# A change to a kernel

A Trainium2 kernel in raw Bass. Each change is traced through the code before it is run; then its result is given, and at the end why.

## The inputs

The reference program's inputs, by name, type and shape:

~~~text
x: float32 [32, 32, 512]
ctx_1024: float32 [32, 257, 512]
L0_xattn_Wq: float32 [512, 512]
L0_xattn_bq: float32 [512]
L0_xattn_Wk: float32 [512, 512]
L0_xattn_bk: float32 [512]
L0_xattn_Wv: float32 [512, 512]
L0_xattn_bv: float32 [512]
L0_xattn_Wo: float32 [512, 512]
L0_xattn_bo: float32 [512]
L0_attn_Wqkv: float32 [512, 512]
L0_attn_temp: float32 [16, 1]
L0_attn_Wout: float32 [512, 512]
L0_attn_bout: float32 [512]
L0_ffn_q_w: float32 [1024, 512]
L0_ffn_k_w: float32 [1024, 512]
L0_ffn_v_w: float32 [64, 512, 128]
L0_ffn_o_w: float32 [64, 128, 512]
L0_ffn_sel_v_w: float32 [64, 512]
L0_ffn_sel_o_w: float32 [64, 512]
L0_ffn_route_scale: float32 [1]
~~~

## The kernel

This version passes the check below. Parts that the changes do not touch are left out, as marked.

~~~python
from contextlib import ExitStack
import concourse.bass as bass
from concourse import mybir
F32 = mybir.dt.float32
F16 = mybir.dt.float16
ALU = mybir.AluOpType
ACT = mybir.ActivationFunctionType
AX = mybir.AxisListType
P = 128
B, T, D = 32, 32, 512
N = B * T
KD = D // P
NT = N // P
HALF = N // 2
TH = NT // 2
BH = B // 2
XH, XD = 16, 32
HJ = XH // KD
FH, E = 8, 8
EC = E // 2
WSCALE = 64.0
ASCALE = 16.0
MASKED = -1.0e30
LN_EPS = 1e-5
SLOTS = 4
UNITS = 4 * TH
ACC, SPLIT, TURN = 4, 2, 2
ACC_BODY = 4 + 2 * NT + NT
def spread(ticks, filler, first=0, last=None):
    last = len(ticks) if last is None else min(last, len(ticks))
    out, done = [], 0
    for n, tick in enumerate(ticks):
        out += tick
        due = len(filler) if n >= last - 1 else len(filler) * max(0, n + 1 - first) // (last - first)
        out += filler[done:due]
        done = max(done, due)
    return out
def norm_steps(ln, f):
    out = [("var", ln, f), ("rstd", ln, f)]
    return out + [("norm", ln, f, t) for t in range(TH)]
def attention_ticks():
    ticks = []
    for n in range(2 * UNITS + 9):
        tick = []
        def at(lag):
            return (n - lag) // UNITS, (n - lag) % UNITS
        def within(lag):
            return lag <= n < 2 * UNITS + lag
        if within(0):
            tick.append(("s", *at(0)))
        if within(1):
            tick.append(("e", *at(1)))
        if within(4) and n % 2 == 1:
            tick.append(("pv", at(4)[0], at(4)[1] // 2))
        if within(2):
            tick.append(("p", *at(2)))
        if within(6) and (n - 6) % 4 == 3:
            tick.append(("at", at(6)[0], at(6)[1] // 4))
        if within(8) and (n - 8) % 4 == 3:
            tick.append(("wo", at(8)[0], at(8)[1] // 4))
        ticks.append(tick)
    return ticks
def mix_steps(f):
    out = norm_steps(1, f)
    for c in range(KD):
        out.append(("w", f, c))
        if c >= 1:
            out.append(("nsum", f, c - 1))
    out += [("nsum", f, KD - 1), ("inv", f)]
    out += [("bias", 1, f, t) for t in range(TH)]
    out += [("lg", f), ("pi", f), ("pb", f, 0), ("pb", f, 1), ("ps", f), ("pb", f, 2), ("pb", f, 3), ("coef", f)] + [("z", f, c) for c in range(KD)] + [("zlow", f, c) for c in range(KD)]
    out += [("wout", f, t) for t in range(TH)]
    return out
def route_steps(f):
    return norm_steps(2, f) + [("gl", f, t) for t in range(TH)] + [("route", f), ("go", f)]
def head0_steps():
    first = [("gate0", 0), ("qk0", 0), ("qk0", 2)] + [("xv0", c * NT + t) for c in range(2) for t in range(TH)]
    rest = [("gate0", 1), ("qk0", 1), ("qk0", 3), ("hs", 0)]
    rest += [("xv0", TH), ("hs", 1), ("xv0", TH + 1), ("xv0", TH + 2), ("he", 0), ("xv0", TH + 3), ("he", 1)]
    rest += [("xv0", NT + TH), ("hp", 0), ("xv0", NT + TH + 1), ("hp", 1), ("hc", 0)]
    rest += [("xv0", NT + TH + 2), ("xv0", NT + TH + 3), ("hc", 1)]
    return first, rest
def front_order():
    out = [("split", "ctx0"), ("split", "wk")] + [("k", 0, c) for c in range(KD)]
    out += [("var", 0, 0), ("rstd", 0, 0), ("split", "wv")]
    out += [("v", 0, t) for t in range(TH)]
    out += norm_steps(0, 0)[2:] + [("split", "wq"), ("split", "ctx1")]
    out += [("bias", 0, 0, t) for t in range(TH)]
    out += [("q", 0, c) for c in range(KD)]
    ticks = attention_ticks()
    kv1 = [("k", 1, c) for c in range(KD)] + [("v", 1, t) for t in range(TH)]
    ln1 = norm_steps(0, 1) + [("bias", 0, 1, t) for t in range(TH)]
    early = [("split", "wo")] + kv1 + ln1 + [("q", 1, c) for c in range(KD)] + [("split", "wqkv"), ("split", "wout")]
    mix0 = [("spread",)] + mix_steps(0)
    cut = UNITS + 9
    out += spread(ticks[:UNITS], early)
    out += spread(ticks[UNITS:cut], [])
    out += spread(ticks[cut:], mix0[:MIX_CUT])
    first, rest = head0_steps()
    chain0 = mix0[MIX_CUT:] + [("split", "sel")] + route_steps(0) + [("ew", 0)]
    chain1 = mix_steps(1)
    out += spread([[x] for x in chain0], chain1[:CHAIN_CUT])
    out += spread([[x] for x in chain1[CHAIN_CUT:] + route_steps(1)], first, 0, FILL_END)
    return place_lows(out) + rest
def place_lows(steps):
    out, pending, age = [], [], 0
    for x in steps:
        if pending and (age >= 3 or x[0] in ("q", "w", "gl", "wo", "qk0", "xv0")):
            out.append(pending.pop())
        out.append(x)
        age += 1
        if x[0] in ("norm", "at"):
            out += pending
            pending, age = [("low", *((f"x{x[1] + 1}", *x[2:]) if x[0] == "norm" else x))], 0
    return out + pending
MIX_CUT, CHAIN_CUT, FILL_END = 17, 22, 40
FRONT = front_order()
_ACC = [x for x in FRONT if x[0] in ("k", "v", "q", "s", "pv", "wo", "w", "lg", "ps", "pb", "wout", "gl", "qk0", "xv0")]
_SPLIT = [(f"x{x[1] + 1}", *x[2:]) if x[0] == "norm" else x for x in FRONT if x[0] in ("norm", "at")]
_TURN = [x for x in FRONT if x[0] in ("p", "pi", "go")]
ACC_AT = {k: n for n, k in enumerate(_ACC)}
SPLIT_AT = {k: n for n, k in enumerate(_SPLIT)}
TURN_AT = {k: n for n, k in enumerate(_TURN)}
NORM_AT = {x[1:]: n for n, x in enumerate(y for y in FRONT if y[0] == "norm")}
RSTD_AT = {x[1:]: n for n, x in enumerate(y for y in FRONT if y[0] == "rstd")}
VAR_AT = {x[1:]: n for n, x in enumerate(y for y in FRONT if y[0] == "var")}
assert len(_SPLIT) % SPLIT == 0 and len(_TURN) % TURN == 0 and ACC_BODY % ACC == 0
def acc_at(kind, h, n):
    off = {"qk": 0, "xv": 4, "out": 4 + 2 * NT}[kind] + n
    if kind == "out":
        h = h + 1
        if isinstance(h, int) and h == FH:
            return len(_ACC) + (FH - 1) * ACC_BODY + n
    elif isinstance(h, int) and h == 0:
        return ACC_AT[kind + "0", n]
    return h * ACC_BODY + (len(_ACC) - ACC_BODY + off)
def acc_bank(kind, n):
    off = {"qk": 0, "xv": 4, "out": 4 + 2 * NT}[kind] + n
    return (len(_ACC) + off) % ACC
def split_at(h, f):
    return h * 2 + (len(_SPLIT) + f)
def turn_at(kind, h, f):
    return h * 4 + (len(_TURN) + {"p": 0, "ctx": 2}[kind] + f)
def perceiver_kernel(nc, x, ctx_t, wk, wv, wq, wo, wqkv_t, wout_t, sel_v_t, sel_o_t,
                     qk_t, v_w, o_w, bq, bk, bv, bo, bout, temp, route_scale, out, gate_dram):
    ctx = ExitStack()
    with ctx:
        def sb(name, shape, dt=F32):
            return ctx.enter_context(nc.sbuf_tensor(name, shape, dt))
        def sem(name):
            return ctx.enter_context(nc.semaphore(name))
        KB = 256
# ... lines 153 to 162 left out
        xres = sb("xres", [P, NT, D])
        xt_split = sb("xt_split", [P, 16 * KB])
        xn = sb("xn", [P, 2, D])
        bo_row = sb("bo_row", [P, D])
        ident = sb("ident", [P, P])
        mask_causal = sb("mask_causal", [P, P])
        mask_batch = sb("mask_batch", [P, P])
        head_sum = sb("head_sum", [P, KD, XH])
        bias_cols = sb("bias_cols", [P, 2, KD])
        temp_row = sb("temp_row", [P, XH])
        rs_col = sb("rs_col", [P, 1])
        ramp = sb("ramp", [P, E])
        stats = sb("stats", [P, 2, TH, 6])
        mv = sb("mv", [P, 2, TH, 2])
        var = sb("var", [P, 2, TH])
        rstd = sb("rstd", [P, 2, TH])
        nw = sb("nw", [P, 2, TH])
        lsum = sb("lsum", [P, 2, 2, TH])
        pi_sum = sb("pi_sum", [XH, 2, BH])
        bv_row = sb("bv_row", [P, D])
        smax = sb("smax", [P, SLOTS, 4])
        ssum = sb("ssum", [P, 2, 4])
        rinv = sb("rinv", [P, 2, 8])
        gsm = sb("gsm", [P, 5, TH * 2 * FH])
        bsm = sb("bsm", [P, 2, 4, KD, BH])
        gate_h = sb("gate_h", [P, NT, E])
        def half_view(region, off, shape, names, **kw):
            size = 1
            for s in shape:
                size *= s
            return region[:, off * KB:].bitcast(F16)[:, 0:size].rearrange(names, **kw)
        def words(region, off, size):
            return region[:, off:off + size]
# ... lines 196 to 209 left out
        def slots(region, n):
            return ([words(region, 2 * KB * s, D) for s in range(2)]
                    + [words(r_stage, (4 * n + 2 * s) * KB, D) for s in range(2)])
# ... lines 213 to 233 left out
        psum = [ctx.enter_context(nc.psum_tensor(f"bank{i}", [P, 512], F32)) for i in range(8)]
        def accb(n):
            return psum[n % ACC]
        def splitb(n):
            return psum[ACC + n % SPLIT]
        def turnb(n):
            return psum[ACC + SPLIT + n % TURN]
        SPLITS = ["ctx0", "wk", "wv", "ctx1", "wq", "wo", "wqkv", "wout", "sel"]
        POOL_SPLITS = ["wo", "wqkv", "wout", "sel"]
# ... lines 243 to 251 left out
        split_ready, split_hi, split_free = sem("split_ready"), sem("split_hi"), sem("split_free")
# ... lines 253 to 256 left out
        var_ready, std_ready, xn_ready = sem("var_ready"), sem("std_ready"), sem("xn_ready")
        rstd_ready = sem("rstd_ready")
# ... lines 259 to 269 left out
        def split_operands(name):
            if name == "ctx0" or name == "ctx1":
                f = int(name[3])
                n = slice(f * HALF, (f + 1) * HALF)
                return ctx_stage[:, :, n], [c[:, :, n] for c in ctx_hl], 1.0, ld_ctx[f], 16
            i = ["wk", "wv", "wq", "wo", "wqkv", "wout", "sel"].index(name)
            if name == "sel":
                return sel_stage, sel_hl, WSCALE, ld_w[6], 32
            src = wstage4[i if i < 4 else i - 2]
            return src, w_hl[i if i < 4 else i - 4], WSCALE, ld_w[i], 16
        block = ctx.enter_context(nc.Block())
        @block.sync
        def _(sp):
            ctx_v = ctx_t.rearrange("(k p) n -> p k n", p=P)
            def weight(w):
                return w.rearrange("(k p) n -> p k n", p=P)
# ... lines 286 to 288 left out
            sp.dma_start(ctx_stage[:, :, HALF:N], ctx_v[:, :, HALF:N]).then_inc(ld_ctx[1], 16)
            sp.dma_start(wstage4[3], weight(wo)).then_inc(ld_w[3], 16)
            sp.wait_ge(w_lo["wq"], 1)
            sp.dma_start(wstage4[2], weight(wqkv_t)).then_inc(ld_w[4], 16)
            sp.wait_ge(w_lo["wo"], 1)
            sp.dma_start(wstage4[3], weight(wout_t)).then_inc(ld_w[5], 16)
            sp.wait_ge(bias_added[0], NT)
            sp.dma_start(bo_row[:, :], bout.partition_broadcast(P)).then_inc(ld_bout, 16)
            sp.wait_ge(split_ready, SPLIT_AT["at", 1, TH - 1] + 1)
            sp.dma_start(sel_stage[:, :, 0:FH * E], weight(sel_v_t)).then_inc(ld_w[6], 16)
            sp.dma_start(sel_stage[:, :, FH * E:P], weight(sel_o_t)).then_inc(ld_w[6], 16)
# ... lines 300 to 323 left out
            for t in range(NT):
                sp.wait_ge(acc_free, acc_at("out", FH - 1, t) + 1)
                sp.dma_start(out_v[t], xres[:, t, :]).then_inc(out_stored, 16)
            sp.wait_ge(out_stored, 16 * NT)
        @block.gpsimd
        def _(pool):
            steps = [0]
            def link(ins):
                steps[0] += 1
                ins.then_inc(pool_step, 1)
                pool.wait_ge(pool_step, steps[0])
            def select(view, pattern, base, mult, op, fill):
                return pool.affine_select(out=view, in_=view, pattern=pattern, compare_op=op, fill=fill,
                                          base=base, channel_multiplier=mult)
# ... lines 338 to 340 left out
            link(select(ident[:, :], [[-1, P]], 0, 1, ALU.not_equal, 1.0))
            pool.memset(vones[:, :, :, XD:XD + 1], 1.0).then_inc(ones_ready, 1)
            mc = mask_causal[:, :].rearrange("p (b j) -> p b j", b=P // T)
            mb = mask_batch[:, :].rearrange("p (b j) -> p b j", b=P // T)
# ... lines 345 to 349 left out
            link(select(head_sum[:, :, :], [[P, KD], [-XD, XH]], 0, 1, ALU.is_ge, 0.0))
            link(select(head_sum[:, :, :], [[-P, KD], [XD, XH]], XD - 1, -1, ALU.is_ge, 0.0))
            for e in range(E):
                last = pool.memset(ramp[:, e:e + 1], float(E - e))
            link(last)
            pool.wait_ge(ld_bias, 16 * 4)
            pool.tensor_tensor(head_sum[:, :, :], head_sum[:, :, :],
                               temp_row[:, :].unsqueeze(1).broadcast_to([P, KD, XH]), ALU.mult)\
                .then_inc(consts_ready, 1)
            def low(name):
                if name not in POOL_SPLITS:
                    return
                src, hl, scale, load, count = split_operands(name)
                pool.wait_ge(w_scaled, POOL_SPLITS.index(name) + 1)
                pool.tensor_tensor(hl[1], src, hl[0], ALU.subtract).then_inc(w_lo[name], 1)
            def norm(ln, f, t):
                n = NORM_AT[ln, f, t]
                pool.wait_ge(rstd_ready, RSTD_AT[ln, f] + 1)
                if n >= 2:
                    o = next(k for k, v in NORM_AT.items() if v == n - 2)
                    pool.wait_ge(split_ready, SPLIT_AT[f"x{o[0] + 1}", o[1], o[2]] + 1)
                pool.tensor_scalar(xn[:, n % 2, :], xres[:, f * TH + t, :], mv[:, f, t, 0:1], rstd[:, f, t:t + 1],
                                   ALU.subtract, ALU.mult).then_inc(xn_ready, 1)
            def bias(block_n, f, t):
                pool.wait_ge([ld_bo, ld_bout][block_n], 16)
                pool.wait_ge(xn_ready, NORM_AT[block_n, f, t] + 1)
                pool.tensor_tensor(xres[:, f * TH + t, :], xres[:, f * TH + t, :], bo_row[:, :], ALU.add)\
                    .then_inc(bias_added[block_n], 1)
            def subtract_max(count, slot):
                pool.wait_ge(max_ready, count)
                s = sbuf[slot].rearrange("p (c k) -> p c k", c=4)
                pool.tensor_tensor(s, s, smax[:, slot, :].unsqueeze(2).broadcast_to([P, 4, P]),
                                   ALU.subtract).then_inc(sub_ready, 1)
            def heads_rows():
                pool.wait_ge(acc_ready, ACC_AT["s", 0, UNITS - 1] + 1)
                link(pool.memset(head_spread[0:XH], 1.0))
                link(select(head_spread[0:XH], [[P, KD], [1, P]], 0, -XD, ALU.is_ge, 0.0))
                select(head_spread[0:XH], [[-P, KD], [-1, P]], XD - 1, XD, ALU.is_ge, 0.0).then_inc(spread_ready, 1)
            def over_norms(f):
                pool.wait_ge(inv_ready, f + 1)
                for c in range(KD):
                    pool.tensor_tensor(wn2[f][:, c, :].rearrange("p (b n) -> p b n", b=BH),
                                       sqT[f][:, c, :].rearrange("p (b n) -> p b n", b=BH),
                                       bsm[:, f, 0, c, :].unsqueeze(2).broadcast_to([P, BH, T]),
                                       ALU.mult).then_inc(wn2_ready, 1)
            def weigh(f, c):
                pool.wait_ge(coef_ready, f + 1)
                wb = wT[f][:, c, :].rearrange("p (b n) -> p b n", b=BH)
                pool.tensor_tensor(wb, wb, bsm[:, f, 3, c, :].unsqueeze(2).broadcast_to([P, BH, T]),
                                   ALU.mult).then_inc(z_ready, 1)
            def normalise(h, f):
                pool.wait_ge(rsum_ready, h * 2 + (f + 1))
                p = pbuf[f].rearrange("p (c k) -> p c k", c=4)
                pool.tensor_tensor(p, p, ssum[:, f, :].unsqueeze(2).broadcast_to([P, 4, P]),
                                   ALU.mult).then_inc(norm_ready, 1)
            def scores(f, n):
                m = f * UNITS + n
                subtract_max(m + 1, m % SLOTS)
            do = {"split": low, "norm": norm, "bias": bias, "s": scores, "spread": heads_rows, "inv": over_norms,
                  "z": weigh, "hs": lambda f: subtract_max(2 * UNITS + f + 1, f), "he": lambda f: normalise(0, f)}
            for kind, *a in FRONT:
                if kind in do:
                    do[kind](*a)
            with pool.Fori(1, FH) as h:
                for f in range(2):
                    subtract_max(h * 2 + (2 * UNITS + f + 1), f)
                for f in range(2):
                    normalise(h, f)
        @block.scalar
        def _(act):
            act.dma_start(wstage4[0], wk.rearrange("(k p) n -> p k n", p=P)).then_inc(ld_w[0], 16)
            x_v = x.rearrange("(t p) d -> t p d", p=P)
            for t in range(TH):
                act.dma_start(xres[:, t, :], x_v[t]).then_inc(ld_x[t], 16)
            act.dma_start(bias_cols[:, 0, :], bq).then_inc(ld_bias, 16)
            act.dma_start(bias_cols[:, 1, :], bk).then_inc(ld_bias, 16)
# ... lines 426 to 429 left out
            for t in range(TH, NT):
                act.dma_start(xres[:, t, :], x_v[t]).then_inc(ld_x[t], 16)
            def high(name):
                src, hl, scale, load, count = split_operands(name)
                act.wait_ge(load, count)
# ... lines 435 to 438 left out
                if name == "sel":
                    act.wait_ge(acc_ready, ACC_AT["q", 1, KD - 1] + 1)
                act.activation(hl[0], src, ACT.Copy, scale=scale).then_inc(w_hi[name], 1)
                if name in POOL_SPLITS:
                    act.wait_ge(w_hi[name], 1)
                    act.activation(src, src, ACT.Copy, scale=scale).then_inc(w_scaled, 1)
            def high_turned(key, f, a):
                g = SPLIT_AT[key, f, a]
                t = f * TH + a
                act.wait_ge(split_ready, g + 1)
                act.activation(xt_hl[0][:, :, t * P:(t + 1) * P],
                               splitb(g)[:, :].rearrange("p (k n) -> p k n", k=KD), ACT.Copy)\
                    .then_inc(split_hi, 1)
            def std(ln, f):
                act.wait_ge(var_ready, VAR_AT[ln, f] + 1)
                act.activation(rstd[:, f, :], var[:, f, :], ACT.Sqrt).then_inc(std_ready, 1)
            def exp_scores(f, n):
                m = f * UNITS + n
                act.wait_ge(sub_ready, m + 1)
                if m >= SLOTS:
                    act.wait_ge(turn_ready, TURN_AT["p", (m - SLOTS) // UNITS, (m - SLOTS) % UNITS] + 1)
                act.activation(pbuf[m % SLOTS], sbuf[m % SLOTS], ACT.Exp, scale=float(XD) ** -0.5)\
                    .then_inc(exp_ready, 1)
            def take_turned(f, n):
                g = TURN_AT["p", f, n]
                m = f * UNITS + n
                act.wait_ge(turn_ready, g + 1)
                if m >= SLOTS:
                    u = (m - SLOTS) // 2
                    act.wait_ge(acc_ready, ACC_AT["pv", u // (UNITS // 2), u % (UNITS // 2)] + 1)
                act.copy(ptbuf[m % SLOTS], turnb(g)[:, :]).then_inc(turn_free, 1)
            def squares(f, c):
                act.wait_ge(acc_free, ACC_AT["w", f, c] + 1)
                if (f, c) == (1, 0):
                    act.wait_ge(w_lo["wout"], 1)
                act.activation(sqT[f][:, c, :], wT[f][:, c, :], ACT.Square).then_inc(sq_ready, 1)
            def exp_logits(f):
                act.wait_ge(acc_free, ACC_AT["lg", f] + 1)
                act.activation(pi[f], pi[f], ACT.Exp).then_inc(lexp_ready, 1)
            def take_pi(f):
                g = TURN_AT["pi", f]
                act.wait_ge(turn_ready, g + 1)
                act.copy(piT[f][0:XH], turnb(g)[0:XH, :]).then_inc(turn_free, 1)
            def high_z(f, c):
                act.wait_ge(z_ready, f * KD + c + 1)
                act.activation(xt_hl[0][:, c, f * HALF:(f + 1) * HALF], wT[f][:, c, :], ACT.Copy)\
                    .then_inc(z_hi, 1)
            def probabilities(f):
                act.wait_ge(rl_ready, f + 1)
                act.activation(route_buf[1], route_buf[0], ACT.Sigmoid).then_inc(prob_ready, 1)
            def take_gates(f):
                g = TURN_AT["go", f]
                act.wait_ge(w_lo["sel"], 1)
                act.wait_ge(turn_ready, g + 1)
                act.copy(goT[:, f * HALF:(f + 1) * HALF], turnb(g)[0:FH * E, :]).then_inc(turn_free, 1)
            def weights_high(h, part):
                if part == 0:
                    act.wait_ge(ld_qk, h * 16 + 16)
                    act.activation(qk_hl[0], stage_qk.rearrange("p (m k n) -> p m k n", m=2, k=KD), ACT.Copy,
                                   scale=WSCALE).then_inc(vw_hi, 1)
                    return
                act.wait_ge(ld_exp, 16 if isinstance(h, int) and h == 0 else h * 32)
                c = part - 1
                act.activation(v_hl[0][:, c], stage_v[:, c].rearrange("p (k n) -> p k n", k=KD), ACT.Copy,
                               scale=WSCALE).then_inc(vw_hi, 1)
            def out_weights_high(h, hl, c):
                act.wait_ge(ld_exp, h * 32 + 48 if not (isinstance(h, int) and h == FH - 1) else 32 * FH)
                act.activation(hl[0][:, c * EC:(c + 1) * EC],
                               stage_v[:, c].rearrange("p (e n) -> p e n", e=EC), ACT.Copy,
                               scale=WSCALE).then_inc(ow_hi, 1)
            def exp_head(h, f):
                act.wait_ge(sub_ready, h * 2 + (2 * UNITS + f + 1))
                first = isinstance(h, int) and h == 0
                act.wait_ge(turn_ready, TURN_AT["p", 1, UNITS - 1] + 1 if first else turn_at("p", h - 1, f) + 1)
                act.activation(pbuf[f], sbuf[f], ACT.Exp, scale=float(P) ** -0.5).then_inc(exp_ready, 1)
            def take_head(h, f):
                if isinstance(h, int) and h == 0:
                    act.wait_ge(gate_stored, 16)
                act.wait_ge(turn_ready, turn_at("p", h, f) + 1)
                act.copy(ptbuf[f], turnb(f)[:, :]).then_inc(turn_free, 1)
            def take_context(h, f):
                act.wait_ge(turn_ready, turn_at("ctx", h, f) + 1)
                if not (isinstance(h, int) and h == 0):
                    act.wait_ge(prod_ready, h * NT)
                act.copy(ctxT[:, f * HALF:(f + 1) * HALF], turnb(f)[:, :]).then_inc(turn_free, 1)
            def gated_high(h, t):
                act.wait_ge(prod_ready, h * NT + (t + 1))
                if not (isinstance(h, int) and h == 0):
                    act.wait_ge(acc_ready, acc_at("out", h - 1, t) + 1)
                act.activation(gated[0][:, t], prod[t % 2], ACT.Copy).then_inc(gated_hi, 1)
            def gating(h, last=False):
                for t in range(NT):
                    if t % TH == 2 % TH and t < TH:
                        take_context(h, 1)
                    gated_high(h, t)
                    if t == 1:
                        act.wait_ge(acc_ready, acc_at("xv", h, 2 * NT - 1) + 1)
                    if t in (1, 3, 5):
                        if not last:
                            weights_high(h + 1, t // 2)
                        elif t > 1:
                            out_weights_high(h, o_hl_last, t // 2 - 1)
            def step(h, last=False):
                act.wait_ge(acc_ready, acc_at("out", h - 2, NT - 1) + 1)
                for f in range(2):
                    exp_head(h, f)
                for c in range(2):
                    out_weights_high(h - 1, o_hl, c)
                for f in range(2):
                    take_head(h, f)
                take_context(h, 0)
                gating(h, last)
            do = {"split": high, "var": std, "norm": lambda ln, f, t: high_turned(f"x{ln + 1}", f, t),
                  "at": lambda f, t: high_turned("at", f, t), "e": exp_scores, "p": take_turned, "w": squares,
                  "lg": exp_logits, "pi": take_pi, "z": high_z, "route": probabilities, "go": take_gates,
                  "ew": lambda h: [weights_high(h, part) for part in range(3)],
                  "hs": lambda f: exp_head(0, f), "hp": lambda f: take_head(0, f)}
            for kind, *a in FRONT:
                if kind in do:
                    do[kind](*a)
            take_context(0, 0)
            gating(0)
            with act.Fori(1, FH - 1) as h:
                step(h)
            step(FH - 1, last=True)
        @block.vector
        def _(dve):
            steps = [0, None]
            def link(ins):
                steps[0] += 1
                ins.then_inc(dve_step, 1)
                dve.wait_ge(dve_step, steps[0] if steps[1] is None else steps[1] + steps[0])
            def low(name):
                if name in POOL_SPLITS:
                    return
                src, hl, scale, load, count = split_operands(name)
                dve.wait_ge(w_hi[name], 1)
                dve.scalar_tensor_tensor(out=hl[1], in0=src, scalar=scale, in1=hl[0], op0=ALU.mult,
                                         op1=ALU.subtract).then_inc(w_lo[name], 1)
            def low_turned(key, f, a):
                g = SPLIT_AT[key, f, a]
                t = f * TH + a
                dve.wait_ge(split_hi, g + 1)
                dve.tensor_tensor(xt_hl[1][:, :, t * P:(t + 1) * P],
                                  splitb(g)[:, :].rearrange("p (k n) -> p k n", k=KD),
                                  xt_hl[0][:, :, t * P:(t + 1) * P], ALU.subtract).then_inc(split_free, 1)
            def variance(ln, f):
                if ln:
                    dve.wait_ge(xn_ready, NORM_AT[ln - 1, f, TH - 1] + 1)
                    dve.wait_ge(acc_free, ACC_AT[["wo", "wout"][ln - 1], f, TH - 1] + 1)
                for t in range(TH):
                    if ln == 0:
                        dve.wait_ge(ld_x[f * TH + t], 16)
                    last = dve.bn_stats(stats[:, f, t, :], xres[:, f * TH + t, :])
                link(last)
                for t in range(TH):
                    last = dve.bn_aggr(mv[:, f, t, :], stats[:, f, t, :])
                link(last)
                dve.tensor_scalar(var[:, f, :], mv[:, f, :, 1], LN_EPS, None, ALU.add).then_inc(var_ready, 1)
            def inverse_std(ln, f):
                r, n = rstd[:, f, :], nw[:, f, :]
                dve.wait_ge(std_ready, VAR_AT[ln, f] + 1)
                link(dve.reciprocal(r, r))
                link(dve.tensor_tensor(n, r, r, ALU.mult))
                link(dve.tensor_tensor(n, n, var[:, f, :], ALU.mult))
                link(dve.tensor_scalar(n, n, -0.5, 1.5, ALU.mult, ALU.add))
                dve.tensor_tensor(r, r, n, ALU.mult).then_inc(rstd_ready, 1)
            def acc(*key):
                g = ACC_AT[key]
                dve.wait_ge(acc_ready, g + 1)
                return accb(g)
            def keys(f, c):
                if f == c == 0:
                    dve.wait_ge(ld_bias, 64)
                dve.tensor_scalar(kT[f][:, c, :], acc("k", f, c)[:, :], 1.0 / WSCALE,
                                  bias_cols[:, 1, c:c + 1], ALU.mult, ALU.add).then_inc(acc_free, 1)
            def values(f, t):
                if f == t == 0:
                    dve.wait_ge(ld_bv, 16)
                    dve.wait_ge(ones_ready, 1)
                dve.scalar_tensor_tensor(out=vones[:, f * TH + t, :, 0:XD],
                                         in0=acc("v", f, t)[:, :].rearrange("p (h d) -> p h d", h=XH),
                                         scalar=1.0 / WSCALE, in1=bv_row[:, :].rearrange("p (h d) -> p h d", h=XH),
                                         op0=ALU.mult, op1=ALU.add).then_inc(acc_free, 1)
            def queries(f, c):
                dve.tensor_scalar(qT[f][:, c, :], acc("q", f, c)[:, :], 1.0 / WSCALE,
                                  bias_cols[:, 0, c:c + 1], ALU.mult, ALU.add).then_inc(acc_free, 1)
            def mask_and_max(bank, mask, slot, free, freed, exps):
# ... lines 627 to 632 left out
                dve.tensor_reduce(smax[:, slot, :], sbuf[slot].rearrange("p (c k) -> p c k", c=4), AX.X,
                                  ALU.max).then_inc(max_ready, 1)
            def scores(f, n):
                m = f * UNITS + n
                if m == 0:
                    dve.wait_ge(consts_ready, 1)
                mask_and_max(acc("s", f, n), mask_causal, m % SLOTS, acc_free, ACC_AT["s", f, n] + 1,
                             m - SLOTS + 1 if m >= SLOTS else None)
            def attended(f, a):
# ... lines 642 to 645 left out
                if n >= SLOTS and half == 0:
                    dve.wait_ge(split_ready, SPLIT_AT["at", (n - SLOTS) // TH, (n - SLOTS) % TH] + 1)
                r = rinv[:, a % 2, :].rearrange("p (j c) -> p j c", j=2)
                dve.wait_ge(acc_free, ACC_AT["pv", f, a])
                link(dve.reciprocal(r, o[:, :, :, XD]))
                att = attn[n % SLOTS].rearrange("p (c j d) -> p j c d", c=KD, j=HJ)
                for j in range(2):
                    ins = dve.tensor_tensor(att[:, 2 * half + j], o[:, j, :, 0:XD],
                                            r[:, j].unsqueeze(2).broadcast_to([P, KD, XD]), ALU.mult)
                    ins.then_inc(att_ready if j == 0 else acc_free, 1)
            def residual(kind, f, a):
                t = f * TH + a
                dve.wait_ge(bias_added[0 if kind == "wo" else 1], t + 1)
                scale = 1.0 / WSCALE if kind == "wo" else 1.0 / (WSCALE * ASCALE)
                dve.scalar_tensor_tensor(out=xres[:, t, :], in0=acc(kind, f, a)[:, :], scalar=scale,
                                         in1=xres[:, t, :], op0=ALU.mult, op1=ALU.add).then_inc(acc_free, 1)
            def spectrum(f, c):
                dve.tensor_scalar(wT[f][:, c, :], acc("w", f, c)[:, :], 1.0 / WSCALE, None, ALU.mult)\
                    .then_inc(acc_free, 1)
            def squares_sum(f, c):
                dve.wait_ge(sq_ready, f * KD + c + 1)
                link(dve.tensor_reduce(bsm[:, f, 1, c, :], sqT[f][:, c, :].rearrange("p (b n) -> p b n", b=BH),
                                       AX.X, ALU.add))
            def inverse_norms(f):
                link(dve.tensor_scalar(bsm[:, f, 1], bsm[:, f, 1], 1e-24, None, ALU.max))
                dve.reciprocal(bsm[:, f, 0], bsm[:, f, 1]).then_inc(inv_ready, 1)
            def logits(f):
                lg = acc("lg", f)[:, 0:TH * XH].rearrange("p (t h) -> p t h", t=TH)
                link(dve.tensor_reduce(lsum[:, f, 0, :], lg, AX.X, ALU.max))
                dve.tensor_tensor(pi[f], lg, lsum[:, f, 0, :].unsqueeze(2).broadcast_to([P, TH, XH]),
                                  ALU.subtract).then_inc(acc_free, 1)
            def membership(f):
                dve.wait_ge(lexp_ready, f + 1)
# ... lines 679 to 685 left out
            def weighted(f, c):
                b = acc("pb", f, c)
                steps[0] += 1
                dve.tensor_tensor(sqT[f][:, c, :], sqT[f][:, c, :], b[:, :], ALU.mult).then_inc(dve_step, 1)
                dve.tensor_tensor(wT[f][:, c, :], wT[f][:, c, :], b[:, :], ALU.mult).then_inc(acc_free, 1)
                dve.wait_ge(dve_step, steps[0])
                link(dve.tensor_reduce(bsm[:, f, 2, c, :], sqT[f][:, c, :].rearrange("p (b n) -> p b n", b=BH),
                                       AX.X, ALU.add))
            def pi_sums(f):
                b = acc("ps", f)[:, 0:KD * BH].rearrange("p (c b) -> p c b", c=KD)
                dve.tensor_scalar(bsm[:, f, 1], b, 1e-8, None, ALU.add).then_inc(acc_free, 1)
                dve.wait_ge(acc_free, ACC_AT["ps", f] + 1)
                link(dve.reciprocal(bsm[:, f, 0], bsm[:, f, 1]))
            def coefficients(f):
                link(dve.tensor_tensor(bsm[:, f, 2], bsm[:, f, 2], bsm[:, f, 0], ALU.mult))
                link(dve.tensor_scalar(bsm[:, f, 2], bsm[:, f, 2], 1.0, -1.0 / ASCALE, ALU.add, ALU.mult))
                dve.reciprocal(bsm[:, f, 3], bsm[:, f, 2]).then_inc(coef_ready, 1)
            def low_z(f, c):
                n = slice(f * HALF, (f + 1) * HALF)
                dve.wait_ge(z_hi, f * KD + c + 1)
                dve.tensor_tensor(xt_hl[1][:, c, n], wT[f][:, c, :], xt_hl[0][:, c, n], ALU.subtract)\
                    .then_inc(z_lo, 1)
            def router_logits(f, t):
                if f == 1 and t == 0:
                    dve.wait_ge(gates_ready, 1)
                z = route_buf[0].rearrange("p (t g) -> p t g", t=TH)
                dve.tensor_scalar(z[:, t, :], acc("gl", f, t)[:, 0:P], 1.0 / WSCALE, None, ALU.mult)\
                    .then_inc(acc_free, 1)
                if t == TH - 1:
                    dve.wait_ge(acc_free, ACC_AT["gl", f, t] + 1)
                    dve.sem_inc(rl_ready, 1)
            def route(f):
                dve.wait_ge(prob_ready, f + 1)
                G = TH * 2 * FH
                def by8(v):
                    return v.rearrange("p (g e) -> p g e", g=G)
                def wide(v):
                    return v.unsqueeze(2).broadcast_to([P, G, E])
# ... lines 724 to 726 left out
                def pick(hot, values, m):
                    link(dve.tensor_reduce(m, values, AX.X, ALU.max))
                    link(dve.tensor_tensor(hot, values, wide(m), ALU.is_equal))
                    link(dve.tensor_tensor(hot, hot, rampb, ALU.mult))
                    link(dve.tensor_reduce(at, hot, AX.X, ALU.max))
                    link(dve.tensor_tensor(hot, hot, wide(at), ALU.is_equal))
# ... lines 733 to 745 left out
            def first_gates(f):
                dve.wait_ge(gates_ready, f + 1)
                n = slice(f * TH, (f + 1) * TH)
                link(dve.tensor_scalar(gate_h[:, n, :], gates[:, n, 0:E], 1.0 / WSCALE, None, ALU.mult))
            def weights_low(h, part):
                dve.wait_ge(vw_hi, h * 3 + (part + 1))
                if part == 0:
                    dve.scalar_tensor_tensor(out=qk_hl[1].rearrange("p m k n -> p (m k n)"), in0=stage_qk,
                                             scalar=WSCALE, in1=qk_hl[0].rearrange("p m k n -> p (m k n)"),
                                             op0=ALU.mult, op1=ALU.subtract).then_inc(vw_lo, 1)
                    return
                c = part - 1
                dve.scalar_tensor_tensor(out=v_hl[1][:, c].rearrange("p k n -> p (k n)"), in0=stage_v[:, c],
                                         scalar=WSCALE, in1=v_hl[0][:, c].rearrange("p k n -> p (k n)"),
                                         op0=ALU.mult, op1=ALU.subtract).then_inc(vw_lo, 1)
            def out_weights_low(h, hl, c):
                dve.wait_ge(ow_hi, h * 2 + (c + 1))
                dve.scalar_tensor_tensor(out=hl[1][:, c * EC:(c + 1) * EC].rearrange("p e n -> p (e n)"),
                                         in0=stage_v[:, c], scalar=WSCALE,
                                         in1=hl[0][:, c * EC:(c + 1) * EC].rearrange("p e n -> p (e n)"),
                                         op0=ALU.mult, op1=ALU.subtract).then_inc(ow_lo, 1)
            def take_out(h, t):
                dve.wait_ge(acc_ready, acc_at("out", h, t) + 1)
                dve.scalar_tensor_tensor(out=xres[:, t, :], in0=accb(acc_bank("out", t))[:, :],
                                         scalar=1.0 / (WSCALE * ASCALE), in1=xres[:, t, :],
                                         op0=ALU.mult, op1=ALU.add).then_inc(acc_free, 1)
            def bank_of(kind, h, n):
                return accb(ACC_AT[kind + "0", n] if isinstance(h, int) and h == 0 else acc_bank(kind, n))
            def take_qk(h, m):
                dve.wait_ge(acc_ready, acc_at("qk", h, m) + 1)
                dve.tensor_scalar(qkT[:, m // 2, (m % 2) * HALF:(m % 2 + 1) * HALF],
                                  bank_of("qk", h, m)[:, :], 1.0 / WSCALE, None, ALU.mult).then_inc(acc_free, 1)
# ... lines 778 to 793 left out
            def head_scores(h, f):
                dve.wait_ge(split_ready, split_at(h, f) + 1)
                mask_and_max(splitb(f), mask_batch, f, split_free, split_at(h, f) + 1,
                             h * 2 + (2 * UNITS + f - 1))
            def softmax_sums(h, f):
                dve.wait_ge(exp_ready, h * 2 + (2 * UNITS + f + 1))
                link(dve.tensor_reduce(ssum[:, f, :], pbuf[f].rearrange("p (c k) -> p c k", c=4), AX.X, ALU.add))
                dve.reciprocal(ssum[:, f, :], ssum[:, f, :]).then_inc(rsum_ready, 1)
            def gate_context(h, t, first):
                if not (first and t < 2):
                    dve.wait_ge(gated_lo, h * NT + (t - 1))
                c = ctxT[:, t * P:(t + 1) * P].unsqueeze(1).broadcast_to([P, E, P])
                dve.scalar_tensor_tensor(out=prod[t % 2], in0=c, scalar=ASCALE,
                                         in1=gate_b[:, :, t * P:(t + 1) * P], op0=ALU.mult,
                                         op1=ALU.mult).then_inc(prod_ready, 1)
            def gated_low(h, t):
                dve.wait_ge(gated_hi, h * NT + (t + 1))
                dve.tensor_tensor(gated[1][:, t], prod[t % 2], gated[0][:, t], ALU.subtract).then_inc(gated_lo, 1)
            def gating(h, first=False, last=False):
                dve.wait_ge(ld_gate, h * 16 + 16)
                for t in range(NT):
                    if not first:
                        take_out(h - 1, t)
                    if t % TH == 0:
                        dve.wait_ge(turn_free, turn_at("ctx", h, t // TH) + 1)
                    gate_context(h, t, first)
                    if t >= 1:
                        gated_low(h, t - 1)
                    if t in (1, 3, 5):
                        if not last:
                            weights_low(h + 1, t // 2)
                        elif t > 1:
                            out_weights_low(h, o_hl_last, t // 2 - 1)
                gated_low(h, NT - 1)
# ... lines 828 to 856 left out
            LINKS = 1 + 2 * NT * (EC - 1) + 2
# ... lines 858 to 866 left out
        def _(pe):
            def begin_acc(n):
                if not isinstance(n, int) or n >= ACC:
                    pe.wait_ge(acc_free, n - (ACC - 1))
            def product(bank, stat, mov, width=D):
                for k in range(KD):
                    for a, b in ((0, 0), (0, 1), (1, 0)):
                        last = pe.matmul(bank[:, 0:width], stat(a, k), mov(b, k),
                                         start=(k == 0 and (a, b) == (0, 0)), stop=(k == KD - 1 and a == 1))
                return last
            def columns(f):
                return slice(f * HALF, (f + 1) * HALF)
            def tile(t):
                return slice(t * P, (t + 1) * P)
            def begin(*key):
                g = ACC_AT[key]
                begin_acc(g)
                return accb(g)
            def project_t(key, w, src, f, c):
                product(begin(*key), lambda z, k: w[z][:, k, tile(c)], lambda z, k: src[z][:, k, columns(f)])\
                    .then_inc(acc_ready, 1)
            def project_n(key, w, src, t, width=D):
                product(begin(*key), lambda z, k: src[z][:, k, tile(t)], lambda z, k: w[z][:, k, 0:width], width)\
                    .then_inc(acc_ready, 1)
            def split_tiles(key, f, t):
                pe.wait_ge(split_free, SPLIT_AT[key, f, t] + 1)
            def keys(f, c):
                if c == 0:
                    pe.wait_ge(w_lo[f"ctx{f}"], 1)
                    pe.wait_ge(w_lo["wk"], 1)
                project_t(("k", f, c), w_hl[0], ctx_hl, f, c)
            def values(f, t):
                if t == 0:
                    pe.wait_ge(w_lo["wv"], 1)
                project_n(("v", f, t), w_hl[1], ctx_hl, f * TH + t)
            def queries(f, c):
                if c == 0:
                    pe.wait_ge(w_lo["wq"], 1)
                    split_tiles("x1", f, TH - 1)
                project_t(("q", f, c), w_hl[2], xt_hl, f, c)
            def turn_tile(key, src):
                g = SPLIT_AT[key]
                if g >= SPLIT:
                    pe.wait_ge(split_free, g - (SPLIT - 1))
                for k in range(KD):
                    last = pe.transpose(splitb(g)[:, tile(k)], src[:, tile(k)], ident[:, :])
                last.then_inc(split_ready, 1)
            def turn_normed(ln, f, t):
                n = NORM_AT[ln, f, t]
                if n == 0:
                    pe.wait_ge(consts_ready, 1)
                pe.wait_ge(xn_ready, n + 1)
                turn_tile((f"x{ln + 1}", f, t), xn[:, n % 2, :])
            def scores(f, n):
                if n == 0:
                    pe.wait_ge(acc_free, ACC_AT["q", f, KD - 1] + 1)
                bank = begin("s", f, n)
                t, j = n // 4, n % 4
                r = slice(XD * j, XD * (j + 1))
                for c in range(KD):
                    last = pe.matmul(bank[:, tile(c)], qT[f][r, c, tile(t)], kT[f][r, c, tile(t)],
                                     start=True, stop=True)
                last.then_inc(acc_ready, 1)
# ... lines 930 to 950 left out
            def turn_attended(f, a):
                n = f * TH + a
                pe.wait_ge(att_ready, 2 * (n + 1))
                pe.wait_ge(acc_free, ACC_AT["pv", f, 2 * a + 1] + 1)
                turn_tile(("at", f, a), attn[n % SLOTS])
            def project_attended(f, a):
                if f == a == 0:
                    pe.wait_ge(w_lo["wo"], 1)
                split_tiles("at", f, a)
                project_n(("wo", f, a), w_hl[3], xt_hl, f * TH + a)
            def spectrum(f, c):
                if c == 0:
                    pe.wait_ge(w_lo["wqkv"], 1)
                    split_tiles("x2", f, TH - 1)
                project_t(("w", f, c), w_hl[0], xt_hl, f, c)
            def logits(f):
                bank = begin("lg", f)
                pe.wait_ge(wn2_ready, KD * (f + 1))
                for t in range(TH):
                    for c in range(KD):
                        last = pe.matmul(bank[:, t * XH:(t + 1) * XH], wn2[f][:, c, tile(t)],
                                         head_sum[:, c, :], start=(c == 0), stop=(c == KD - 1))
                last.then_inc(acc_ready, 1)
            def turn_pi(f):
                g = TURN_AT["pi", f]
                pe.wait_ge(pi_ready, f + 1)
                pe.wait_ge(turn_free, g - (TURN - 1))
                for t in range(TH):
                    last = pe.transpose(turnb(g)[0:XH, tile(t)], pi[f][:, t, :], ident[:, :])
                last.then_inc(turn_ready, 1)
            def spread_pi(f, c):
                if c == 0:
                    pe.wait_ge(spread_ready, 1)
                    pe.wait_ge(turn_free, TURN_AT["pi", f] + 1)
                pe.matmul(begin("pb", f, c)[:, :], head_spread[0:XH, c, :], piT[f][0:XH, :],
                          start=True, stop=True).then_inc(acc_ready, 1)
            def spread_sums(f):
                bank = begin("ps", f)
                pe.wait_ge(pisum_ready, f + 1)
                for c in range(KD):
                    last = pe.matmul(bank[:, c * BH:(c + 1) * BH], head_spread[0:XH, c, :], pi_sum[:, f, :],
                                     start=True, stop=True)
                last.then_inc(acc_ready, 1)
            def mix_out(f, t):
                if t == 0:
                    pe.wait_ge(w_lo["wout"], 1)
                    pe.wait_ge(z_lo, KD * (f + 1))
                project_n(("wout", f, t), w_hl[1], xt_hl, f * TH + t)
            def router_logits(f, t):
                if t == 0:
                    pe.wait_ge(w_lo["sel"], 1)
                    split_tiles("x3", f, TH - 1)
                project_n(("gl", f, t), sel_hl, xt_hl, f * TH + t, P)
            def turn_gates(f):
                g = TURN_AT["go", f]
                pe.wait_ge(gates_ready, f + 1)
                pe.wait_ge(turn_free, g - (TURN - 1))
                for t in range(TH):
                    last = pe.transpose(turnb(g)[0:FH * E, tile(t)], gates[:, f * TH + t, FH * E:2 * FH * E],
                                        ident[:, :])
                last.then_inc(turn_ready, 1)
            def bank_of(kind, h, n):
                return accb(ACC_AT[kind + "0", n] if isinstance(h, int) and h == 0 else acc_bank(kind, n))
            def head_qk(h, m):
                begin_acc(acc_at("qk", h, m))
                product(bank_of("qk", h, m), lambda z, k: qk_hl[z][:, m // 2, k, :],
                        lambda z, k: xt_hl[z][:, k, columns(m % 2)]).then_inc(acc_ready, 1)
            def head_values(h, n):
                c, t = n // NT, n % NT
                begin_acc(acc_at("xv", h, n))
                product(bank_of("xv", h, n), lambda z, k: xt_hl[z][:, k, tile(t)],
                        lambda z, k: v_hl[z][:, c, k, :]).then_inc(acc_ready, 1)
            def head_scores(h, f):
                n = split_at(h, f)
                pe.wait_ge(acc_free, acc_at("qk", h, 3) + 1)
                pe.wait_ge(split_free, n - (SPLIT - 1))
                for t in range(TH):
                    q = tile(f * TH + t)
                    last = pe.matmul(splitb(f)[:, tile(t)], qkT[:, 0, q], qkT[:, 1, q], start=True, stop=True)
                last.then_inc(split_ready, 1)
            def head_turn(h, f):
                n = turn_at("p", h, f)
                pe.wait_ge(norm_ready, h * 2 + (f + 1))
                pe.wait_ge(turn_free, n - (TURN - 1))
                for t in range(TH):
                    last = pe.transpose(turnb(f)[:, tile(t)], pbuf[f][:, tile(t)], ident[:, :])
                last.then_inc(turn_ready, 1)
            def head_context(h, f):
                n = turn_at("ctx", h, f)
                pe.wait_ge(acc_free, acc_at("xv", h, NT + TH * (f + 1) - 1) + 1)
                pe.wait_ge(turn_free, n - (TURN - 1))
                for t in range(TH):
                    last = pe.matmul(turnb(f)[:, tile(t)], v_head[:, f * TH + t, :], ptbuf[f][:, tile(t)],
                                     start=True, stop=True)
                last.then_inc(turn_ready, 1)
# ... lines 1046 to 1073 left out
            def experts_ready(h):
                pe.wait_ge(vw_lo, 3 * (h + 1))
# ... lines 1076 to 1090 left out
_OUT = (N, D)
def kernel(**inputs):
# ... lines 1093 to 1116 left out
    args = [nc.dram_tensor(n, v.shape, mybir.dt.from_np(v.dtype), kind="ExternalInput").ap()
# ... lines 1118 to 1120 left out
    out = nc.dram_tensor("out", _OUT, F32, kind="ExternalOutput").ap()
    gate_dram = nc.dram_tensor("gate_dram", (FH * E, N), F32, kind="Internal").ap()
# ... lines 1123 to 1126 left out
~~~

## The check

Each version is built for the chip and then run in the instruction-level simulator with its race detector on. The run must end, and the outputs must be finite and agree with the reference within bounds. A version can fail by a data race, a semaphore race, a deadlock, NaN or inf, wrong values, a read of memory that it has not written, or a refusal by the build. The simulator fills memory that was never written with NaN and refuses most reads of bytes that still belong to an earlier tile. The race detector takes semaphore waits and drains, with what follows from them, as order. Queue order serves between TensorE's matmuls and transposes, except in the row-tile case below; on another engine it does not order a compute instruction's write after an earlier compute instruction's read, whatever the distance. It also counts as data races, when nothing orders them, two engines on one PSUM bank and 32-partition quadrant, reads included; two matmuls from different row tiles of one tiling mode into one bank and quadrant; and two Pool instructions in which different Q7 cores both read or both write the same 16 partitions, the cores being counted from each operand's start partition. A wait on an engine's compute instruction covers its earlier compute instructions. Most reads of SBUF or PSUM bytes last written under another tensor's name are refused, padding included.

## Change 1, to the kernel above

~~~diff
--- before.py
+++ after.py
@@ -37,7 +37,12 @@
     return out
 def norm_steps(ln, f):
     out = [("var", ln, f), ("rstd", ln, f)]
-    return out + [("norm", ln, f, t) for t in range(TH)]
+    for t in range(TH + 1):
+        if t < TH:
+            out.append(("norm", ln, f, t))
+        if t >= 1:
+            out.append(("high", f"x{ln + 1}", f, t - 1))
+    return out
 def attention_ticks():
     ticks = []
     for n in range(2 * UNITS + 9):
@@ -55,7 +60,7 @@
         if within(2):
             tick.append(("p", *at(2)))
         if within(6) and (n - 6) % 4 == 3:
-            tick.append(("at", at(6)[0], at(6)[1] // 4))
+            tick += [("at", at(6)[0], at(6)[1] // 4), ("high", "at", at(6)[0], at(6)[1] // 4)]
         if within(8) and (n - 8) % 4 == 3:
             tick.append(("wo", at(8)[0], at(8)[1] // 4))
         ticks.append(tick)
@@ -109,9 +114,9 @@
             out.append(pending.pop())
         out.append(x)
         age += 1
-        if x[0] in ("norm", "at"):
+        if x[0] == "high":
             out += pending
-            pending, age = [("low", *((f"x{x[1] + 1}", *x[2:]) if x[0] == "norm" else x))], 0
+            pending, age = [("low", *x[1:])], 0
     return out + pending
 MIX_CUT, CHAIN_CUT, FILL_END = 17, 22, 40
 FRONT = front_order()
@@ -177,6 +182,7 @@
         var = sb("var", [P, 2, TH])
         rstd = sb("rstd", [P, 2, TH])
         nw = sb("nw", [P, 2, TH])
+        shift = sb("shift", [P, 2, TH])
         lsum = sb("lsum", [P, 2, 2, TH])
         pi_sum = sb("pi_sum", [XH, 2, BH])
         bv_row = sb("bv_row", [P, D])
@@ -362,14 +368,6 @@
                 src, hl, scale, load, count = split_operands(name)
                 pool.wait_ge(w_scaled, POOL_SPLITS.index(name) + 1)
                 pool.tensor_tensor(hl[1], src, hl[0], ALU.subtract).then_inc(w_lo[name], 1)
-            def norm(ln, f, t):
-                n = NORM_AT[ln, f, t]
-                pool.wait_ge(rstd_ready, RSTD_AT[ln, f] + 1)
-                if n >= 2:
-                    o = next(k for k, v in NORM_AT.items() if v == n - 2)
-                    pool.wait_ge(split_ready, SPLIT_AT[f"x{o[0] + 1}", o[1], o[2]] + 1)
-                pool.tensor_scalar(xn[:, n % 2, :], xres[:, f * TH + t, :], mv[:, f, t, 0:1], rstd[:, f, t:t + 1],
-                                   ALU.subtract, ALU.mult).then_inc(xn_ready, 1)
             def bias(block_n, f, t):
                 pool.wait_ge([ld_bo, ld_bout][block_n], 16)
                 pool.wait_ge(xn_ready, NORM_AT[block_n, f, t] + 1)
@@ -405,7 +403,7 @@
             def scores(f, n):
                 m = f * UNITS + n
                 subtract_max(m + 1, m % SLOTS)
-            do = {"split": low, "norm": norm, "bias": bias, "s": scores, "spread": heads_rows, "inv": over_norms,
+            do = {"split": low, "bias": bias, "s": scores, "spread": heads_rows, "inv": over_norms,
                   "z": weigh, "hs": lambda f: subtract_max(2 * UNITS + f + 1, f), "he": lambda f: normalise(0, f)}
             for kind, *a in FRONT:
                 if kind in do:
@@ -452,6 +450,14 @@
             def std(ln, f):
                 act.wait_ge(var_ready, VAR_AT[ln, f] + 1)
                 act.activation(rstd[:, f, :], var[:, f, :], ACT.Sqrt).then_inc(std_ready, 1)
+            def norm(ln, f, t):
+                n = NORM_AT[ln, f, t]
+                act.wait_ge(rstd_ready, RSTD_AT[ln, f] + 1)
+                if n >= 2:
+                    o = next(k for k, v in NORM_AT.items() if v == n - 2)
+                    act.wait_ge(split_ready, SPLIT_AT[f"x{o[0] + 1}", o[1], o[2]] + 1)
+                act.activation(xn[:, n % 2, :], xres[:, f * TH + t, :], ACT.Identity, scale=rstd[:, f, t:t + 1],
+                               bias=shift[:, f, t:t + 1]).then_inc(xn_ready, 1)
             def exp_scores(f, n):
                 m = f * UNITS + n
                 act.wait_ge(sub_ready, m + 1)
@@ -548,8 +554,7 @@
                     take_head(h, f)
                 take_context(h, 0)
                 gating(h, last)
-            do = {"split": high, "var": std, "norm": lambda ln, f, t: high_turned(f"x{ln + 1}", f, t),
-                  "at": lambda f, t: high_turned("at", f, t), "e": exp_scores, "p": take_turned, "w": squares,
+            do = {"split": high, "var": std, "norm": norm, "high": high_turned, "e": exp_scores, "p": take_turned, "w": squares,
                   "lg": exp_logits, "pi": take_pi, "z": high_z, "route": probabilities, "go": take_gates,
                   "ew": lambda h: [weights_high(h, part) for part in range(3)],
                   "hs": lambda f: exp_head(0, f), "hp": lambda f: take_head(0, f)}
@@ -602,7 +607,9 @@
                 link(dve.tensor_tensor(n, r, r, ALU.mult))
                 link(dve.tensor_tensor(n, n, var[:, f, :], ALU.mult))
                 link(dve.tensor_scalar(n, n, -0.5, 1.5, ALU.mult, ALU.add))
-                dve.tensor_tensor(r, r, n, ALU.mult).then_inc(rstd_ready, 1)
+                link(dve.tensor_tensor(r, r, n, ALU.mult))
+                dve.scalar_tensor_tensor(out=shift[:, f, :], in0=mv[:, f, :, 0], scalar=-1.0, in1=r,
+                                         op0=ALU.mult, op1=ALU.mult).then_inc(rstd_ready, 1)
             def acc(*key):
                 g = ACC_AT[key]
                 dve.wait_ge(acc_ready, g + 1)
~~~

### Trace

1. The hunks in order.
- `norm_steps`: interleaves `("high", "x..", f, t-1)` one step behind `norm`.
- `attention_ticks`: each `at` gets a `high` right behind it.
- `place_lows`: a `low` now follows `high` instead of `norm`/`at`.
- New `shift` buffer, [P, 2, TH] F32.
- `norm` leaves Pool (`rstd_ready` and `split_ready` waits, `xn` write, `xn_ready`).
- ACT gains `norm` with `ACT.Identity`, scale `rstd`, bias `shift`. Its `do` maps `high` to `high_turned`.
- `inverse_std` links `r*n`, then writes `shift` and increments `rstd_ready`.
- `MIX_CUT`, `CHAIN_CUT`, `FILL_END`, `_SPLIT` and the semaphore formulas keep their text.

2. Is `shift` written before it is read, and is the formula right? `link(dve.tensor_tensor(r, r, n, ALU.mult))` completes before `shift = -mean * r`, whose `rstd_ready` ACT awaits with `RSTD_AT[ln, f] + 1`. Identity gives `rstd*x - mean*rstd`, the same value. The operands are [P,1] F32 in SBUF, which the Trainium skill's ScalarE page allows for scale and bias. The buffer adds 32 bytes per partition. This closes.

3. Are `rstd`, `shift`, `mv` and `xres` safe from the next layer's writes? `variance` waits `xn_ready >= NORM_AT[ln-1, f, TH-1] + 1`, which covers ACT's reads. Pool's `bias` also waits `xn_ready` before it rewrites `xres`. ACT's first read of `xres` follows `rstd_ready`, which follows DVE's `ld_x` waits. The slot of `xn` is guarded by `split_ready` of the norm two earlier. These close.

4. Alone, four norms run as norm0, norm1, high0, norm2, high1, norm3, high2, high3. PE's norm2 (g=2) waits `split_free >= 1`. That is low0, placed after high1, and it needs `split_hi >= 1` from high0. ACT's high1 needs transpose 1, already possible. Norm3 needs low1 likewise. No cycle appears.

5. The counters assume more: `low_turned` waits `split_hi >= g + 1` and `turn_tile` waits `split_free >= g - 1`, with g taken from the order of `norm` and `at`. Is the order of `high` the same once attention ticks are mixed in? UNITS=16. `early` has 1 + 8 + 14 + 4 + 2 = 29 entries: indices 11 norm0, 12 norm1, 13 high0, 14 norm2, 15 high1, 16 norm3, 17 high2, 18 high3. Before tick 9, 29*9//16 = 16 entries are out. Tick 9 holds `at(0,0)` and its high. Norms of f=0 use g 0..3, so norm0..norm2 are 4, 5, 6, the `at` is 7 and norm3 is 8. The highs run 4, 5, 7, 6, 8, so the orders differ.

6. What follows at tick 9? After 18 entries (29*10//16), norm3 and high2 come directly behind high at. ACT can reach high2, so `split_hi` reaches 8 and low at (g=7) runs, giving `split_free` = 7. PE's norm3 (g=8) waits for 7 and overwrites bank g%2 = 0, which still holds tile 6 for its low. In tick 10 DVE takes `s` (0,10), whose matmul comes behind that transpose on PE, and only then comes low 6. So low 6 subtracts against the wrong tile. It also reads bank 0 while ACT's high3 (g=8) may read it, with no wait between the two. So there are wrong low halves and a same-bank read/read conflict, but the run goes on.

7. The next mixed region is `ticks[25:]` with `mix0[:17]`: spread, var, rstd, norm0, norm1, high0, norm2, and so on. `spread` has 16 ticks, and due is 17*(i+1)//16 = 1, 2, 3, 4, 5, 6 for i=0..5. Tick 29 (i=4) has `(29-6)%4 == 3`, hence `at(1,1)` and its high. Norm0 of x2 is already out from i=3, its high0 is not. Let norm0 be g; then `at(1,1)` is g+1 and norm1 is g+2.

8. The list from there reads: norm0; tick 29 with `at(1,1)`, high at; norm1; tick 30 with `s(1,14)`, `e(1,13)`, `p(1,12)`; high0. `place_lows` counts norm1, s, e as age 3 after high at, so low at lands before `p`. No `wo` falls in tick 29, since (29-8)%4 = 1, and none in tick 30.

9. Each engine by hand. All lows up to g-1 are done, so `split_free` = g and `split_hi` = g. PE runs `at(1,1)`, whose wait is `split_free >= (g+1)-1 = g`, met. ACT does high at: `split_ready >= g+2` is met, `split_hi` = g+1. ACT does norm1 and raises `xn_ready`. PE at norm1 waits `split_free >= (g+2)-1 = g+1`. The only next increment is DVE's low at.

10. DVE's low at waits `split_hi >= (g+1)+1 = g+2`. The value is g+1, and the missing increment is high0 on ACT. ACT must first pass `e(1,13)` and then `p(1,12)`, whose `take_turned` waits `turn_ready >= TURN_AT["p", 1, 12] + 1`. That transpose stands behind norm1 in PE's list, and PE is held there. DVE reaches low at only after `s(1,14)`, itself behind norm1 on PE, so DVE stops even earlier. The cycle is PE norm1 -> DVE low at -> ACT high0 -> ACT p(1,12) -> PE p(1,12) -> PE norm1.

11. Could an unseen line break it? `turn_probs` is left out, but it is PE's `p` step and the count in `turn_ready` includes it. Neither `split_hi` nor `split_free` has another printed source for these counts before this point. Earlier inversions do not help: totals at tick 29 balance, since every `high` before norm0 has been issued. At tick 25 `at(1,0)` precedes all filler, and ticks 17 and 21 have no filler.

12. Do the list assertions refuse the build first? `_SPLIT` and `_TURN` contain the same number of entries as before, so their parity is unchanged, and raw code with explicit waits has no slot search that would find the cycle.

13. Weighing. Two consequences of one ordering fault exist. At tick 9, tile 6's low uses the wrong data, and two reads of one bank are unordered, which the race check could report if it acts during the run. At ticks 29 and 30 the wait cycle is certain on every schedule and prevents the run from ending, so no output could be compared. The forecast is a deadlock, with a PSUM bank race as the main alternative.

Verdict before the run: it deadlocks (chance of passing: 2 in 100).

### Result

The version failed with a data race.

~~~text
PsumBankConflict: PSUM bank conflict (core 0): Activation READ(bank4) and the earlier DVE READ(bank4) both use PSUM bank 4, partitions 0-31, and nothing orders them: the earlier instruction is DVE instruction #94 and engine Activation is only synchronized with DVE instructions through #91.
Prior Instruction I-1224 : DVE TensorTensor wait:S[split_hi]>=7 out=[dt.float16@xt_split_set+4864:[[8192, 128], [1024, 4], [1, 128]]] in=[dt.float32@bank4_set:[[512, 128], [1, 512]], dt.float16@xt_split_set+768:[[8192, 128], [1024, 4], [1, 128]]] op=AluOpType.subtract  update:S[split_free]++1
Current Instruction I-494 : ACT Activation wait:S[split_ready]>=9 out=[dt.float16@xt_split_set+896:[[8192, 128], [1024, 4], [1, 128]]] in=[dt.float32@bank4_set:[[512, 128], [1, 512]], 0, 1, 0] func=ActivationFunctionType.Copy  update:S[split_hi]++1
~~~

## Trying a fix

Step 6 found this: ACT's high with `split_ready` >= 9 (g=8) reads bank4 unordered against DVE's low with `split_hi` >= 7 (g=6). Steps 7-10 add the second place. Highs and lows must follow `_SPLIT` order, low g-2 before transpose g; `place_lows` sees the mixed list, so belongs there.

~~~diff
--- before.py
+++ after.py
@@ -108,8 +108,23 @@
     out += spread([[x] for x in chain1[CHAIN_CUT:] + route_steps(1)], first, 0, FILL_END)
     return place_lows(out) + rest
+def order_highs(steps):
+    out, owed = [], []
+    for x in steps:
+        if x[0] == "high":
+            while x in owed:
+                out.append(owed.pop(0))
+            continue
+        while x[0] in ("norm", "at") and len(owed) > (1 if x[0] == "norm" else 0):
+            out.append(owed.pop(0))
+        out.append(x)
+        if x[0] == "norm":
+            owed.append(("high", f"x{x[1] + 1}", *x[2:]))
+        elif x[0] == "at":
+            owed.append(("high", *x))
+    return out
 def place_lows(steps):
     out, pending, age = [], [], 0
-    for x in steps:
-        if pending and (age >= 3 or x[0] in ("q", "w", "gl", "wo", "qk0", "xv0")):
+    for x in order_highs(steps):
+        if pending and (age >= 3 or x[0] in ("norm", "at", "q", "w", "gl", "wo", "qk0", "xv0")):
             out.append(pending.pop())
         out.append(x)
@@ -119,5 +134,5 @@
             pending, age = [("low", *x[1:])], 0
     return out + pending
-MIX_CUT, CHAIN_CUT, FILL_END = 17, 22, 40
+MIX_CUT, CHAIN_CUT, FILL_END = 21, 26, 40
 FRONT = front_order()
 _ACC = [x for x in FRONT if x[0] in ("k", "v", "q", "s", "pv", "wo", "w", "lg", "ps", "pb", "wout", "gl", "qk0", "xv0")]
~~~

A first-in-first-out queue issues every high in `_SPLIT` order; an `at` drains it, a norm leaves at most one owed. Pending lows go before the next norm or `at`, so each transpose finds low g-2 earlier in the list, which also removes the cycle of step 10. The cuts grow by 4, the number of inserted highs, so both lists divide at their former steps. Left-out buffer aliases that relied on the old spacing remain the main risk. Chance of passing: 83 in 100.

The patched version passed the check.

The run confirms that the patch cures the fault. It does not show whether the new `MIX_CUT` and `CHAIN_CUT` are needed, since the patch was not run without them, nor was the patched version run on a chip. Flushing low g-1 before an `at` is more order than needed, and the high drained there gives up its one-norm lag. "a norm leaves at most one owed" is false: the loop leaves one, then the norm appends its own, making two.

## Why change 1 failed

`SPLIT_AT` numbers the tiles in `norm` and `at` order, and a wait for a count covers a tile only if no increment of a later tile can fill the count in its place. Here lows 0 to 5 and low 7 supply the 7 that PE awaits before transpose 8, so the even bank is released without low 6.

Before the change each high was issued by the `norm` or `at` step itself, and `place_lows` took the lows from the same steps, so the counts meant tile order.

The rule that two engines' reads on one bank and quadrant conflict comes from the check. The Trainium skill's PSUM page measures ScalarE/VectorE read collisions as error 1004 with wrong data. A chip is harmed even when the reads do not coincide: DVE's scores of tick 10 precede low 6, and their matmul follows transpose 8 on PE, so low 6 always reads tile 8's data (not run).

The trace in hindsight. Step 6 had the failing pair exactly, "with no wait between the two". Its "but the run goes on" was false under the check, which stopped at that pair. Step 13 went wrong: it demoted the pair to something the check "could report if it acts during the run" and placed first a cycle that "prevents the run from ending".

It was assumed that a fault ending the run outranks an earlier unordered access. The stated check runs its detector during the simulation. The list puts the race at ticks 9 and 10 and the cycle at ticks 29 and 30, so the race is met first. Missing order does not depend on whether the reads overlap.

The cycle of steps 7 to 10 recounts correctly but was not reached. The patched version lacks it: with `MIX_CUT` at 21, norm1 comes before `at(1,1)`, high0 and high1 are drained before that `at`, and its low is placed before norm2. The wrong low half of step 6 is gone there too.

To carry over. When a change delays one stage of a pipeline whose waits count by another list's order, merge the lists and compare the orders. If several faults follow, rank an unordered access early in the run above a deadlock later in it.
